# A change to a kernel

A Trainium2 kernel in raw Bass. Each change is traced through the code before it is run; then its result is given, and at the end why.

## The inputs

From the reference program:

~~~python
kernel_name = 'mk_cond_resid_d2_seqx_r2_b13ec0'
~~~

The reference program's inputs, by name, type and shape:

~~~text
x: float32 [8, 1024, 512]
cond_512: float32 [8, 256]
L0_cond_weight: float32 [512, 512]
L0_cond_bias: float32 [512]
L0_cond_affine_w: float32 [512, 256]
L0_cond_affine_b: float32 [512]
L1_cond_k_aff_w: float32 [512, 256]
L1_cond_k_aff_b: float32 [512]
L1_cond_k_w: float32 [512, 512]
L1_cond_k_b: float32 [512]
L1_cond_o_aff_w: float32 [512, 256]
L1_cond_o_aff_b: float32 [512]
L1_cond_o_w: float32 [512, 512]
L1_cond_o_b: float32 [512]
~~~

## The kernel

This version passes the check below. Parts that the changes do not touch are left out, as marked.

~~~python
from contextlib import ExitStack
import concourse.bass as bass
from concourse import mybir
F32 = mybir.dt.float32
F32R = mybir.dt.float32r
ALU = mybir.AluOpType
ACT = mybir.ActivationFunctionType
AX_X = mybir.AxisListType.X
P = 128
HEADS = 16
EPS = 1e-8
CLAMP = 256.0
DMA = 16
def build(nc, xT, condT, wT, affT, aff_b, lin_b, block_ones, token_mask, head_diag, dim_eye, outT):
    F, NT = xT.shape
    SD, B = condT.shape
    HD = F // HEADS
    KB = F // P
    SB = SD // P
    HR = P // HD
    T = 256
    N = NT // T
    PER_BATCH = NT // B // T
    R = P // HD
    TB = T // R
    TG = P // HEADS
    NG = T // TG
    QS = 8
    CT = 4
    PB = 512 // P
    NPB = QS // PB
    DEPTH = 4
    NX1 = DEPTH + 2
    FIRST_LOOP = DEPTH + 2
    NLB = 4
# ... lines 36 to 38 left out
    POOL_GROUPS = 3
    L0, K, O = range(3)
    assert HR == R == CT == 4 and TG == 8 and NG == 32 and TB == 2 * CT * QS
    xT_v = xT.rearrange("(k p) t -> p k t", p=P)
    outT_v = outT.rearrange("(k p) t -> p k t", p=P)
    with ExitStack() as ctx:
# ... lines 45 to 48 left out
        def sem(name):
            return ctx.enter_context(nc.semaphore(name))
# ... lines 51 to 55 left out
        demod = [sb(f"demod{l}", [KB, B]) for l in range(3)]
# ... lines 57 to 59 left out
        bias_sb = [sb(f"bias{l}", [KB]) for l in range(3)]
        cond_sb = sb("cond", [SB, HD])
        eps_sb = sb("eps", [1])
        tok_mask = sb("tok_mask", [TG])
        odd_mask = sb("odd_mask", [2])
        x_sb = sb("x", [2, KB, T])
        x1_sb = sb("x1", [NX1, KB, T])
        x_hi, x_lo = sb("x_hi", [2, KB, T], F32R), sb("x_lo", [2, KB, T], F32R)
        x1_hi, x1_lo = sb("x1_hi", [KB, T], F32R), sb("x1_lo", [KB, T], F32R)
        kx_sb = sb("kx", [2, KB, T])
        k_st = sb("k_st", [HEADS, TB])
        k_rhs = sb("k_rhs", [TB, HEADS])
        k_bd = sb("k_bd", [R, TB, HEADS])
        k_v = sb("k_v", [R, 2 * QS, HEADS])
        v_sb = sb("v", [2, NG, HD])
        sc = sb("sc", [NG, HEADS])
        mx = sb("mx", [NG])
        total = sb("total", [NG])
        rcp = sb("rcp", [NG])
        p_turned = sb("p_turned", [NG, HEADS])
        p_bd = sb("p_bd", [NG, TG, HEADS])
        y_sb = sb("y", [HEADS, 2, TB // 2])
# ... lines 82 to 94 stand in the diff
        v_dram = nc.dram_tensor("v_turned", (2, P, TB * HEADS), F32).ap()
        y_dram = nc.dram_tensor("y_turned", (2, F, T), F32).ap()
        def halves(t, a, b, n=2):
            names = [f"d{d}" for d in range(len(t.shape) - 1)]
            flat = t.rearrange(f"p {' '.join(names)} -> p ({' '.join(names)})")
            return [flat[:, h * a * b:(h + 1) * a * b].rearrange("p (a b) -> p a b", a=a) for h in range(n)]
        aff_v = [halves(t, SB, F, 1)[0] for t in (o_sb[:, 0], y_sb[:, :, :, :], yr_sb[:, :, :])]
        w_raw = halves(p_bd[:, :, :, :], KB, F) + halves(v_sb[:, :, :, :], KB, F, 1)
        w_sq = [halves(t, KB, F, 1)[0] for t in (x1_sb[:, 1:3], kx_sb[:, :], o_sb[:, :])]
        parts = (KB, 2, 2)
        lin_ps = ps("lin_ps", [NLB, 512])
        s_ps = ps("s_ps", [2, 512])
        y_ps = ps("y_ps", [NPB, 512])
        ld_w = [[sem(f"ld_w{l}_{h}") for h in range(parts[l])] for l in range(3)]
        ld_cond, ld_small = sem("ld_cond"), sem("ld_small")
        ld_aff = [sem(f"ld_aff{l}") for l in range(3)]
        ld_x = [sem(f"ld_x{i}") for i in range(2)]
        ld_x0 = [sem(f"ld_x0_{h}") for h in range(2)]
        v_out_landed, v_in_landed = sem("v_out_landed"), sem("v_in_landed")
        k_out_landed, k_in_landed = sem("k_out_landed"), sem("k_in_landed")
        y_out_landed, y_in_landed = sem("y_out_landed"), sem("y_in_landed")
        y_last_landed = [sem(f"y_last_landed{h}") for h in range(2)]
        st_o = [sem(f"st_o{i}") for i in range(2)]
        st_x = [sem(f"st_x{i}") for i in range(2)]
        g_eps, g_pad, g_warm, g_zero = sem("g_eps"), sem("g_pad"), sem("g_warm"), sem("g_zero")
        g_kbd, a_kbd, v_kbd = sem("g_kbd"), sem("a_kbd"), sem("v_kbd")
        v_odd = sem("v_odd")
        pe_style, v_stt, v_style = sem("pe_style"), sem("v_stt"), sem("v_style")
        v_ssq, a_wsq = sem("v_ssq"), sem("a_wsq")
        pe_norm, a_norm, v_nt, v_demod = sem("pe_norm"), sem("a_norm"), sem("v_nt"), sem("v_demod")
        a_whi, v_wlo = sem("a_whi"), sem("v_wlo")
        pe_lin, a_lin = sem("pe_lin"), sem("a_lin")
        a_xhi, v_xlo = sem("a_xhi"), sem("v_xlo")
        v_clip, v_x1 = sem("v_clip"), sem("v_x1")
        a_x1hi, v_x1lo = sem("a_x1hi"), sem("v_x1lo")
        v_krhs, v_v = sem("v_krhs"), sem("v_v")
# ... lines 131 to 140 stand in the diff
            return [(step, c)]
        def split_done(l, h):
            return sum(parts[:l]) + h + 1
        last = N - 1
        def pe_steps(i):
            return blocks(L0, i) + blocks(O, i - 4) + blocks(K, i) + one("pv", i - 2) + one("scores", i - 1)
        pe_program = (
            [("warm", WARM_STYLES)] + one("styles", L0) + [("warm", WARM_L0)] + [("lin", L0, 0, 0, 2)] + one("norms", L0)
            + blocks(L0, 0, [2]) + one("styles", K) + blocks(L0, 0, [3]) + blocks(L0, 1) + one("norms", K)
            + blocks(K, 0) + one("styles", O) + blocks(L0, 2) + blocks(K, 1) + one("norms", O) + blocks(L0, 3)
            + one("scores", 0)
            + blocks(K, 2) + blocks(L0, 4) + one("scores", 1) + one("pv", 0)
            + blocks(K, 3) + blocks(L0, 5) + one("scores", 2) + one("pv", 1)
            + blocks(K, 4) + blocks(O, 0) + one("scores", 3) + one("pv", 2)
            + blocks(K, 5) + blocks(O, 1) + one("scores", 4) + one("pv", 3))
# ... lines 156 to 163 stand in the diff
        for step in pe_program:
            if step[0] == "lin":
                l, c, m, *width = step[1:]
                for j in range(m, m + sum(width or [1])):
                    block_no[(l, c, j)] = len(block_no)
        def done(l, c, m):
            return block_no[(l, c, m)] + 1
        block = ctx.enter_context(nc.Block())
        @block.sync
        def _(sp):
            def load_first_x(h):
                ks = slice(h * KB // 2, (h + 1) * KB // 2)
                sp.dma_start(x_sb[:, 0, ks], xT_v[:, ks, 0:T]).then_inc(ld_x0[h], DMA)
            def load_x(c):
                if c >= 2:
                    sp.wait_ge(v_x1, 2 * (c - 1))
                sp.dma_start(x_sb[:, c % 2], xT_v[:, :, c * T:(c + 1) * T]).then_inc(ld_x[c % 2], DMA)
            def load_affine(l):
                sp.dma_start(aff_v[l], affT[l].rearrange("(s p) f -> p s f", p=P)).then_inc(ld_aff[l], DMA)
            def load_affine_bias(l):
                sp.dma_start(affb_sb[l][:], aff_b[l]).then_inc(ld_aff[l], DMA)
            def load_weights(l, h):
                ks = slice(h * KB // parts[l], (h + 1) * KB // parts[l])
                sp.dma_start(w_raw[l][:, ks], wT[l].rearrange("(k p) f -> p k f", p=P)[:, ks]).then_inc(
                    ld_w[l][h], DMA)
            def k_to_dram(c):
                sp.wait_ge(a_lin, done(K, c, KB - 1))
                if c >= 2:
                    sp.wait_ge(k_in_landed, DMA * HR * (c - 1))
                sp.dma_start(k_dram[c % 2].rearrange("(k p) t -> p k t", p=P), kx_sb[:, c % 2]).then_inc(
                    k_out_landed, DMA)
            def k_blocks_to_dram(c, ms):
                sp.wait_ge(k_in_landed, DMA * HR * (c - 1))
                for m in ms:
                    sp.wait_ge(a_lin, done(K, c, m))
                    sp.dma_start(k_dram[c % 2].rearrange("(k p) t -> p k t", p=P)[:, m], kx_sb[:, c % 2, m]
                                 ).then_inc(k_out_landed, DMA)
            def k_from_dram(c):
                sp.wait_ge(k_out_landed, DMA * k_transfers(c))
                if c:
                    sp.wait_ge(v_krhs, c)
# ... lines 205 to 209 left out
            def v_to_dram(c):
                sp.wait_ge(v_krhs, c + 1)
                if c >= 2:
                    sp.wait_ge(v_in_landed, DMA * CT * (c - 1))
                sp.dma_start(v_dram[c % 2], k_rhs[:, :, :].rearrange("p w n -> p (w n)")).then_inc(v_out_landed, DMA)
            def v_from_dram(c):
                sp.wait_ge(v_out_landed, DMA * (c + 1))
                if c:
                    sp.wait_ge(v_v, c)
                src = v_dram[c % 2].rearrange("(r d) (c s) -> d r c s", d=HD, c=CT)
                for ct in range(CT):
                    sp.dma_start(k_v[HD * ct:HD * (ct + 1)].rearrange("p r x n -> p r (x n)"),
                                 src[:, :, ct]).then_inc(v_in_landed, DMA)
            def y_to_dram(c, js=range(HR)):
                sp.wait_ge(a_y, 2 * (c + 1))
                if c >= 2:
                    sp.wait_ge(y_in_landed, DMA * (c - 1))
                for j in js:
                    sp.dma_start(y_dram[c % 2].rearrange("(n d) t -> d n t", d=HD)[:, :, j * TB:(j + 1) * TB],
                                 y_sb[HD * j:HD * (j + 1), :, :, :].rearrange("p n l s -> p n (l s)")
# ... lines 230 to 246 stand in the diff
                sp.dma_start(outT_v[:, ks, c * T:(c + 1) * T], sums_of(c)[:, ks]).then_inc(
                    st_x[c % 2] if c in (last - 3, last - 2) else st_o[c % 2], DMA)
            load_affine(L0)
            sp.dma_start(cond_sb[:, :, 0:B], condT.rearrange("(s p) b -> p s b", p=P)).then_inc(ld_cond, DMA)
            load_affine_bias(L0)
            for h in range(2):
# ... lines 253 to 256 left out
            for l in range(3):
                sp.dma_start(bias_sb[l][:], lin_b[l]).then_inc(ld_small, DMA)
            sp.dma_start(tok_mask[:], token_mask).then_inc(ld_small, DMA)
            for l in (K, O):
# ... lines 261 to 289 left out
            y_from_dram(1)
            k_from_dram(4)
            v_from_dram(3)
            y_to_dram(2)
            y_from_dram(2)
            store(0, 0, 1)
            v_to_dram(4)
            for i in range(FIRST_LOOP, last - 1):
                k_to_dram(i - 1)
                k_from_dram(i - 1)
                v_from_dram(i - 2)
                y_to_dram(i - 3)
                store(i - 5, 0, 1)
                y_from_dram(i - 3)
                load_x(i + 2)
                v_to_dram(i - 1)
            k_to_dram(last - 2)
            k_from_dram(last - 2)
            v_from_dram(last - 3)
# ... lines 309 to 342 stand in the diff
            pool.memset(p_turned[:, 0:TG, :], 0.0).then_inc(g_warm, 1)
            pool.memset(cond_sb[:, :, B:HD], 0.0).then_inc(g_pad, 1)
            for l in range(3):
                pool.memset(style_sq[l][:, :, B:HD], 0.0).then_inc(g_pad, 1)
            pool.memset(eps_sb[:, :], EPS).then_inc(g_eps, 1)
# ... lines 348 to 358 stand in the diff
                if l == K:
                    return x1_parts(c)
                return (x_hi[:, c % 2], x_lo[:, c % 2]) if l == L0 else (y_hi[:, c % 2], y_lo[:, c % 2])
            split = {L0: (a_xhi, v_xlo), K: (a_x1hi, v_x1lo), O: (a_yhi, v_ylo)}
            def linear(l, c, m, width=1):
                n = block_no[(l, c, m)]
                if n >= NLB:
                    pe.wait_ge(a_lin, n - NLB + 1)
# ... lines 367 to 369 left out
                for q, (k, w, r) in enumerate(passes):
# ... lines 371 to 378 left out
                    for j in range(width):
                        mm = pe.matmul(lin_ps[:, (n + j) % NLB, 0:T], w[:, k, (m + j) * P:(m + j + 1) * P], r[:, k, :],
                                       start=(q == 0), stop=(q == len(passes) - 1))
                        if q == len(passes) - 1:
                            mm.then_inc(pe_lin, 1)
            def warm(n):
                pe.wait_ge(g_warm, 1)
                idle = p_turned[:, 0:TG, :].rearrange("p g h -> p (g h)")
                for _ in range(n):
                    pe.matmul(s_ps[:, 0, 0:P], idle, idle, start=True, stop=True)
            def columns_turned(t, k):
                return t[:, k].rearrange("p (m j i) -> p j m i", j=4, i=HD)
            def styles(l):
# ... lines 392 to 395 left out
                for s in range(SB):
                    for j in range(4):
                        mm = pe.matmul(y_ps[HD * j:HD * (j + 1), 0, l * P:(l + 1) * P], cond_sb[:, s, :],
                                       columns_turned(aff_v[l], s)[:, j], start=(s == 0), stop=(s == SB - 1))
                mm.then_inc(pe_style, 1)
            def norms(l):
                pe.wait_ge(v_ssq, l + 1)
                pe.wait_ge(a_wsq, l + 1)
                pe.wait_ge(g_pad, l + 2)
                for k in range(KB):
                    for j in range(4):
                        mm = pe.matmul(y_ps[HD * j:HD * (j + 1), 1, l * P:(l + 1) * P], style_sq[l][:, k, :],
# ... lines 408 to 420 stand in the diff
                    for q in range(QS // 2):
                        for ct in range(CT):
                            w = (ct * 2 + x) * QS + 2 * q
                            mm = pe.matmul(s_ps[HD * ct:HD * (ct + 1), x, q * P:(q + 1) * P],
                                           k_rhs[:, w:w + 2].rearrange("p w n -> p (w n)"),
                                           k_bd[:, :, w:w + 2].rearrange("p r w n -> p r (w n)"),
                                           start=True, stop=True)
# ... lines 428 to 434 stand in the diff
                else:
                    pe.wait_ge(a_y, 2 * c)
                for q in range(QS):
                    for j in range(4):
                        hi, x = j // 2, j % 2
                        grp = ((x * QS // 2 + q // 2) * 2 + hi) * 2 + q % 2
                        mm = pe.matmul(y_ps[HD * j:HD * (j + 1), q // PB, (q % PB) * P:(q % PB + 1) * P],
                                       v_sb[:, c % 2, j * QS + q],
                                       p_bd[:, grp].rearrange("p t h -> p (t h)"), start=True, stop=True)
                mm.then_inc(pe_pv, 1)
            stages = {"warm": warm, "lin": linear, "styles": styles, "norms": norms, "scores": scores, "pv": pv}
# ... lines 446 to 448 left out
        def _(act):
            evacuated = []
            def evacuate(l, c, m, out):
                evacuated.append((l, c, m))
                assert done(l, c, m) == len(evacuated)
                act.wait_ge(pe_lin, done(l, c, m))
                b = c // PER_BATCH
                if c == 0 and m == 0:
                    act.wait_ge(v_demod, l + 1)
                src = lin_ps[:, block_no[(l, c, m)] % NLB, 0:T]
                if l == O:
                    src = src.rearrange("p (j l s) -> p j l s", j=4, l=2)
                act.activation(out, src, ACT.Identity, bias=bias_sb[l][:, m:m + 1],
                               scale=demod[l][:, m, b:b + 1]).then_inc(a_lin, 1)
# ... lines 463 to 469 left out
            def x_hi_of(c, h):
# ... lines 471 to 474 left out
                if c >= 2:
                    act.wait_ge(pe_lin, done(L0, c - 2, KB - 1))
                hi_part(L0, c, h, x_hi[:, c % 2], x_sb[:, c % 2], a_xhi)
            def weights_hi(l, h):
                ks = slice(h * KB // parts[l], (h + 1) * KB // parts[l])
                act.wait_ge(ld_w[l][h], DMA)
                act.activation(w_hi[l][:, ks], w_raw[l][:, ks], ACT.Copy).then_inc(a_whi, 1)
# ... lines 482 to 501 left out
            act.wait_ge(ld_small, DMA * SMALL)
            def x1_hi_of(c, h):
                if c and h == 0:
                    act.wait_ge(pe_lin, done(K, c - 1, KB - 1) if c < last else done(L0, last - 1, KB - 1))
                act.wait_ge(v_x1, 2 * c + h + 1)
                hi_part(K, c, h, x1_parts(c)[0], x1_sb[:, c % NX1], a_x1hi)
            def y_hi_of(c, h):
                if c == last:
                    act.wait_ge(y_last_landed[h], DMA)
                else:
                    act.wait_ge(y_in_landed, DMA * (c + 1))
                if c >= 2:
                    act.wait_ge(pe_lin, done(O, c - 2, KB - 1))
                hi_part(O, c, h, y_hi[:, c % 2], results_of(c), a_yhi)
            def even_scores(c):
                if c == 0:
                    act.wait_ge(v_wlo, split_done(O, 1))
                    act.wait_ge(v_odd, 1)
                else:
                    act.wait_ge(v_pt, c)
# ... lines 522 to 524 left out
            def evacuate_y(c, l):
                if c and l == 0:
                    act.wait_ge(y_out_landed, DMA * HR * c)
                act.wait_ge(pe_pv, c + 1)
# ... lines 529 to 531 left out
            def results_to_dram(c):
                act.wait_ge(a_y, 2 * (c + 1))
                act.wait_ge(y_in_landed, DMA * (c - 1))
                for j in range(HR // 2, HR):
                    act.dma_start(y_dram[c % 2].rearrange("(n d) t -> d n t", d=HD)[:, :, j * TB:(j + 1) * TB],
                                  y_sb[HD * j:HD * (j + 1), :, :, :].rearrange("p n l s -> p n (l s)")
                                  ).then_inc(y_out_landed, DMA)
            def exponentials(c):
                act.wait_ge(v_sub, c + 1)
                act.activation(sc[:], sc[:], ACT.Exp, scale=SCALE).then_inc(a_exp, 1)
            def spread_some(c, t):
                act.wait_ge(v_pt, c + 1)
                act.wait_ge(pe_pv, c)
                act.activation(p_bd[:, :, TG // 2 + t, :], p_turned[:], ACT.Copy,
                               scale=tok_mask[:, TG // 2 + t:TG // 2 + t + 1]).then_inc(a_pbd, 1)
            def copy_keys(c):
# ... lines 548 to 554 stand in the diff
                    act.wait_ge(v_out, 2 * (c - NX1 + 1))
                evacuate(L0, c, m, x1_sb[:, c % NX1, m])
            def k_out(c, m):
                if m == 0 and c >= 2:
                    act.wait_ge(k_out_landed, DMA * (c - 1))
                evacuate(K, c, m, kx_sb[:, c % 2, m])
            def o_out(c, m):
                if m == 0 and c in (last - 3, last - 2):
                    act.wait_ge(v_x1, 2 * (c + 3))
                elif m == 0 and c >= 2:
                    act.wait_ge(st_o[c % 2], DMA * (c // 2 if c < last - 1 else last // 2 - 1))
                evacuate(O, c, m, sums_of(c)[:, m].rearrange("p (l j s) -> p j l s", l=2, j=4))
            def act_steps(i):
                c0, c1, c2, c3, c4 = range(i, i - 5, -1)
                return [
                    (c2, even_scores), (c0, l0_out, 0), (c2, exponentials), (c0, l0_out, 1), (c0, l0_out, 2),
                    (c0, x1_hi_of, 0), (c0, l0_out, 3), (c4, o_out, 0), (c0, x1_hi_of, 1), (c2, spread_some, 0),
                    (c4, o_out, 1), (c2, spread_some, 1), (i + 1, x_hi_of, 0), (c4, o_out, 2), (c2, spread_some, 2),
                    (i + 1, x_hi_of, 1), (c4, o_out, 3), (c2, spread_some, 3), (c1, copy_keys), (c0, k_out, 0),
                    (c3, y_hi_of, 0), (c0, k_out, 1), (c3, y_hi_of, 1), (c0, k_out, 2), (c0, k_out, 3),
                    (c2, evacuate_y, 0), (c2, evacuate_y, 1)]
            act_head = [
# ... lines 577 to 581 left out
                (O, weights_squared), (3, x_hi_of, 0), (1, k_out, 0), (3, x_hi_of, 1), (1, k_out, 1), (1, k_out, 2),
                (1, k_out, 3), (O, roots), (2, x1_hi_of, 0), (2, x1_hi_of, 1), (0, copy_keys), (3, l0_out, 0),
                (3, l0_out, 1), (3, l0_out, 2), (3, l0_out, 3), (4, x_hi_of, 0), (4, x_hi_of, 1), (0, even_scores),
                (2, k_out, 0), (2, k_out, 1), (0, exponentials), (2, k_out, 2), (1, copy_keys), (2, k_out, 3),
                (3, x1_hi_of, 0), (3, x1_hi_of, 1), (0, spread_some, 0), (4, l0_out, 0), (0, spread_some, 1),
                (0, spread_some, 2), (4, l0_out, 1), (0, spread_some, 3), (4, l0_out, 2), (4, l0_out, 3),
                (5, x_hi_of, 0), (5, x_hi_of, 1), (1, even_scores), (0, evacuate_y, 0), (0, evacuate_y, 1),
                (3, k_out, 0), (1, exponentials), (2, copy_keys), (3, k_out, 1), (3, k_out, 2), (3, k_out, 3),
                (1, spread_some, 0), (4, x1_hi_of, 0), (1, spread_some, 1), (5, l0_out, 0), (4, x1_hi_of, 1),
                (1, spread_some, 2), (5, l0_out, 1), (1, spread_some, 3), (5, l0_out, 2), (5, l0_out, 3),
                (0, y_hi_of, 0), (0, y_hi_of, 1), (2, even_scores), (6, x_hi_of, 0), (6, x_hi_of, 1),
                (1, evacuate_y, 0), (1, evacuate_y, 1), (4, k_out, 0), (2, exponentials), (4, k_out, 1),
                (3, copy_keys), (4, k_out, 2), (2, spread_some, 0), (2, spread_some, 1), (4, k_out, 3),
                (2, spread_some, 2), (2, spread_some, 3), (5, x1_hi_of, 0), (5, x1_hi_of, 1), (0, o_out, 0),
                (0, o_out, 1), (0, o_out, 2), (0, o_out, 3), (3, even_scores), (2, evacuate_y, 0), (2, evacuate_y, 1),
                (3, exponentials), (1, y_hi_of, 0), (1, y_hi_of, 1), (5, k_out, 0), (5, k_out, 1),
                (3, spread_some, 0), (5, k_out, 2), (3, spread_some, 1), (5, k_out, 3), (3, spread_some, 2),
                (3, spread_some, 3), (4, copy_keys), (1, o_out, 0), (1, o_out, 1), (1, o_out, 2), (1, o_out, 3),
                (2, y_hi_of, 0), (2, y_hi_of, 1), (3, evacuate_y, 0), (3, evacuate_y, 1)]
            act_tail = [
                (last - 3, even_scores), (last, x_hi_of, 0), (last, x_hi_of, 1), (last - 1, l0_out, 0),
# ... lines 603 to 628 stand in the diff
        def _(dve):
            def lo_part(l, c, h, out, src, hi, made, raised):
                b = c // PER_BATCH
                dve.wait_ge(made, 2 * c + h + 1)
                for k in range(h * KB // 2, (h + 1) * KB // 2):
                    v = dve.scalar_tensor_tensor(out=out[:, k], in0=src[:, k], scalar=style[l][:, k, b:b + 1],
                                                 in1=hi[:, k], op0=ALU.mult, op1=ALU.subtract)
# ... lines 636 to 638 left out
            def x1_lo_of(c, h):
                lo_part(K, c, h, x1_parts(c)[1], x1_sb[:, c % NX1], x1_parts(c)[0], a_x1hi, v_x1lo)
            def y_lo_of(c, h):
                lo_part(O, c, h, y_lo[:, c % 2], results_of(c), y_hi[:, c % 2], a_yhi, v_ylo)
            def style_of(l):
                dve.wait_ge(pe_style, l + 1)
                dve.transpose(style_t[:].rearrange("p m b -> p (m b)"), y_ps[:, 0, l * P:(l + 1) * P]).then_inc(v_stt, 1)
                dve.wait_ge(v_stt, l + 1)
                dve.scalar_tensor_tensor(
                    out=style[l][:], in0=style_t[:, :, 0:B], scalar=GAIN[l],
                    in1=affb_sb[l][:].unsqueeze(2).to_broadcast([P, KB, B]),
                    op0=ALU.mult, op1=ALU.add).then_inc(v_style, 1)
                dve.wait_ge(v_style, l + 1)
                dve.tensor_tensor(style_sq[l][:, :, 0:B], style[l][:], style[l][:], ALU.mult).then_inc(v_ssq, 1)
            def weights_lo(l, h):
                ks = slice(h * KB // parts[l], (h + 1) * KB // parts[l])
                dve.wait_ge(a_whi, split_done(l, h))
                dve.tensor_tensor(w_lo[l][:, ks], w_raw[l][:, ks], w_hi[l][:, ks], ALU.subtract).then_inc(v_wlo, 1)
            def demod_of(l):
# ... lines 658 to 661 left out
                dve.reciprocal(demod[l][:], norm_t[:, :, 0:B]).then_inc(v_demod, 1)
# ... lines 663 to 672 left out
            dve.wait_ge(ld_small, DMA * SMALL)
            dve.tensor_reduce(out=odd_mask[:], in_=tok_mask[:].rearrange("p (a o) -> p o a", o=2), axis=AX_X,
                              op=ALU.add).then_inc(v_odd, 1)
            def turn_k(c):
                dve.wait_ge(k_in_landed, DMA * R * (c + 1))
# ... lines 678 to 682 left out
            def copy_last_keys(c):
                dve.wait_ge(v_krhs, c + 1)
                dve.tensor_copy(k_bd[HD:2 * HD, 1], k_rhs[HD:2 * HD]).then_inc(v_kbd, 1)
            def turn_v(c):
                if c == 0:
                    dve.wait_ge(a_wsq, 3)
                    dve.wait_ge(v_wlo, split_done(O, 1))
                dve.wait_ge(v_in_landed, DMA * CT * (c + 1))
                if c >= 2:
                    dve.wait_ge(pe_pv, c - 1)
# ... lines 693 to 696 left out
            def make_x1(c, h):
                x1h = x1_sb[:, c % NX1, h * half:(h + 1) * half]
                dve.wait_ge(a_lin, done(L0, c, (h + 1) * half - 1))
                dve.tensor_scalar(x1h, x1h, CLAMP, -CLAMP, ALU.min, ALU.max).then_inc(v_clip, 1)
                dve.wait_ge(v_clip, 2 * c + h + 1)
                dve.tensor_tensor(x1h, x1h, x_sb[:, c % 2, h * half:(h + 1) * half], ALU.add).then_inc(v_x1, 1)
            def merge_scores(c):
                dve.wait_ge(a_even, c + 1)
                odd = s_ps[:, :, :].rearrange("p x (g o n) -> p (x g) o n", o=2, n=HEADS)[:, :, 1]
                dve.scalar_tensor_tensor(out=sc[:], in0=odd, scalar=odd_mask[:, 1:2], in1=sc[:],
                                         op0=ALU.mult, op1=ALU.add).then_inc(v_sc, 1)
            def subtract_maxima(c):
                dve.wait_ge(v_sc, c + 1)
                dve.tensor_reduce(out=mx[:], in_=sc[:], axis=AX_X, op=ALU.max).then_inc(v_max, 1)
                dve.wait_ge(v_max, c + 1)
                dve.tensor_tensor(sc[:], sc[:], mx[:].unsqueeze(2).to_broadcast([P, NG, HEADS]),
                                  ALU.subtract).then_inc(v_sub, 1)
            def finish(c, h):
# ... lines 715 to 720 stand in the diff
                dve.tensor_reduce(out=total[:], in_=sc[:], axis=AX_X, op=ALU.add).then_inc(v_sum, 1)
                dve.wait_ge(v_sum, c + 1)
                dve.reciprocal(rcp[:], total[:]).then_inc(v_rcp, 1)
            def normalise(c):
                dve.wait_ge(v_rcp, c + 1)
# ... lines 726 to 740 stand in the diff
                c0, c1, c2, c3, c4 = range(i, i - 5, -1)
                return [
                    (c2, merge_scores), (c2, subtract_maxima), (c0, make_x1, 0), (c2, sums), (c2, normalise),
                    (c0, make_x1, 1), (c0, x1_lo_of, 0), (c0, x1_lo_of, 1), (c2, spread_probabilities), (c1, turn_k),
                    (c2, turn_v), (i + 1, x_lo_of, 0), (i + 1, x_lo_of, 1), (c4, finish, 0), (c4, finish, 1),
                    (c3, y_lo_of, 0), (c3, y_lo_of, 1)]
            dve_head = [
                (K, style_of), (0, make_x1, 0), (K, weights_lo, 0), (0, make_x1, 1), (0, x1_lo_of, 0),
                (K, weights_lo, 1), (0, x1_lo_of, 1), (1, make_x1, 0), (K, demod_of), (1, make_x1, 1),
                (2, x_lo_of, 0), (2, x_lo_of, 1), (O, style_of), (1, x1_lo_of, 0), (1, x1_lo_of, 1), (2, make_x1, 0),
                (O, weights_lo, 0), (2, make_x1, 1), (3, x_lo_of, 0), (3, x_lo_of, 1), (0, turn_k),
                (O, weights_lo, 1), (2, x1_lo_of, 0), (2, x1_lo_of, 1), (O, demod_of), (3, make_x1, 0),
                (3, make_x1, 1), (4, x_lo_of, 0), (4, x_lo_of, 1), (0, merge_scores), (0, subtract_maxima),
                (1, turn_k), (0, sums), (0, normalise), (0, turn_v), (0, spread_probabilities), (3, x1_lo_of, 0),
                (3, x1_lo_of, 1), (4, make_x1, 0), (4, make_x1, 1), (1, merge_scores), (1, subtract_maxima),
                (5, x_lo_of, 0), (5, x_lo_of, 1), (2, turn_k), (1, sums), (1, normalise), (1, turn_v),
                (1, spread_probabilities), (4, x1_lo_of, 0), (4, x1_lo_of, 1), (5, make_x1, 0), (5, make_x1, 1),
                (0, y_lo_of, 0), (0, y_lo_of, 1), (2, merge_scores), (2, subtract_maxima), (3, turn_k), (2, sums),
                (2, normalise), (2, turn_v), (2, spread_probabilities), (5, x1_lo_of, 0), (5, x1_lo_of, 1),
                (6, x_lo_of, 0), (6, x_lo_of, 1), (0, finish, 0), (0, finish, 1), (3, merge_scores),
                (3, subtract_maxima), (3, sums), (1, y_lo_of, 0), (1, y_lo_of, 1), (3, normalise), (4, turn_k),
                (3, turn_v), (3, spread_probabilities), (1, finish, 0), (1, finish, 1), (2, y_lo_of, 0),
                (2, y_lo_of, 1)]
# ... lines 764 to 782 stand in the diff
_LAYERS = (("L0_cond_weight", "L0_cond_affine_w", "L0_cond_affine_b", "L0_cond_bias"),
           ("L1_cond_k_w", "L1_cond_k_aff_w", "L1_cond_k_aff_b", "L1_cond_k_b"),
           ("L1_cond_o_w", "L1_cond_o_aff_w", "L1_cond_o_aff_b", "L1_cond_o_b"))
def kernel(**inputs):
    import numpy as np
    import concourse.bacc as bacc
    from concourse.bass_utils import run_bass_kernel_spmd
    x = np.asarray(inputs["x"])
    B, L, F = x.shape
    part = np.arange(P)
    cols = lambda v: np.ascontiguousarray(np.asarray(v).reshape(F // P, P).T)
    turned = lambda a: np.ascontiguousarray(np.asarray(a).T)
    arrays = {"xT": turned(x.reshape(B * L, F)), "condT": turned(inputs["cond_512"])}
    for l, (w, aw, ab, b) in enumerate(_LAYERS):
        arrays[f"wT{l}"], arrays[f"affT{l}"] = turned(inputs[w]), turned(inputs[aw])
        arrays[f"aff_b{l}"], arrays[f"lin_b{l}"] = cols(inputs[ab]), cols(inputs[b])
    HD = F // HEADS
    arrays["block_ones"] = (part[:, None] // HEADS == part[None, :] // HEADS).astype(np.float32)
    arrays["token_mask"] = (part[:, None] // HEADS == np.arange(P // HEADS)[None, :]).astype(np.float32)
# ... lines 802 to 805 left out
    outT = nc.dram_tensor("outT", (F, B * L), F32, kind="ExternalOutput").ap()
# ... lines 807 to 811 left out
~~~

## The check

Each version is built for the chip and then run in the instruction-level simulator with its race detector on. The run must end, and the outputs must be finite and agree with the reference within bounds. A version can fail by a data race, a semaphore race, a deadlock, NaN or inf, wrong values, a read of memory that it has not written, or a refusal by the build. The simulator fills memory that was never written with NaN and refuses most reads of bytes that still belong to an earlier tile. The race detector takes semaphore waits and drains, with what follows from them, as order. Queue order serves between TensorE's matmuls and transposes, except in the row-tile case below; on another engine it does not order a compute instruction's write after an earlier compute instruction's read, whatever the distance. It also counts as data races, when nothing orders them, two engines on one PSUM bank and 32-partition quadrant, reads included; two matmuls from different row tiles of one tiling mode into one bank and quadrant; and two Pool instructions in which different Q7 cores both read or both write the same 16 partitions, the cores being counted from each operand's start partition. A wait on an engine's compute instruction covers its earlier compute instructions. Most reads of SBUF or PSUM bytes last written under another tensor's name are refused, padding included.

## Change 1, to the kernel above

~~~diff
--- before.py
+++ after.py
@@ -82,13 +82,18 @@
         yr_sb = sb("yr", [KB, T])
         y_hi, y_lo = sb("y_hi", [2, KB, T], F32R), sb("y_lo", [2, KB, T], F32R)
         o_sb = sb("o", [2, KB, T])
-        yr_last = kx_sb[:, 1 - (N - 1) % 2]
         def x1_parts(c):
             return (x1_hi, x1_lo) if c < N - 1 else (x_hi[:, N % 2], x_lo[:, N % 2])
         def k_transfers(c):
             return c + 1 + (KB - 1) * max(c - N + 3, 0)
         def results_of(c):
-            return yr_sb if c < N - 1 else yr_last
+            return kx_sb[:, (c + 1) % 2] if c in (N - 3, N - 2) else yr_sb[:]
+        def pool_groups(c):
+            return POOL_GROUPS - max(c - N + 3, 0)
+        def spread_by(c):
+            return (3, 2, 3) if c >= N - 3 else (TG // 2, 0, TG // 2)
+        def spread_done(e, c):
+            return sum(spread_by(b)[e] for b in range(c + 1))
         def sums_of(c):
             return x_sb[:, c % 2] if c in (N - 4, N - 3) else o_sb[:, c % 2]
         k_dram = nc.dram_tensor("k_turned", (2, F, T), F32).ap()
@@ -131,10 +136,10 @@
         pe_s, a_even, v_sc = sem("pe_s"), sem("a_even"), sem("v_sc")
         v_max, v_sub, a_exp = sem("v_max"), sem("v_sub"), sem("a_exp")
         v_sum, v_rcp, v_prob, v_pt = sem("v_sum"), sem("v_rcp"), sem("v_prob"), sem("v_pt")
-        v_pbd, a_pbd = sem("v_pbd"), sem("a_pbd")
+        v_pbd, a_pbd, g_pbd = sem("v_pbd"), sem("a_pbd"), sem("g_pbd")
         pe_pv, a_y = sem("pe_pv"), sem("a_y")
         a_yhi, v_ylo = sem("a_yhi"), sem("v_ylo")
-        v_out = sem("v_out")
+        v_out, g_bias = sem("v_out"), sem("g_bias")
         def blocks(l, c, ms=range(KB)):
             return [("lin", l, c, m) for m in ms]
         def one(step, c):
@@ -156,8 +161,8 @@
         pe_program += [step for i in range(FIRST_LOOP, last - 1) for step in pe_steps(i)]
         pe_program += (
             blocks(L0, last - 1) + blocks(L0, last) + blocks(K, last - 1) + one("pv", last - 3) + one("scores", last - 2)
-            + blocks(K, last) + blocks(O, last - 5, [0, 1]) + one("scores", last - 1) + blocks(O, last - 5, [2, 3])
-            + one("pv", last - 2) + blocks(O, last - 4, [0]) + one("scores", last) + blocks(O, last - 4, [1, 2, 3])
+            + blocks(K, last) + blocks(O, last - 5, [0, 1, 2]) + one("scores", last - 1) + blocks(O, last - 5, [3])
+            + one("pv", last - 2) + blocks(O, last - 4, [0, 1, 2]) + one("scores", last) + blocks(O, last - 4, [3])
             + one("pv", last - 1) + blocks(O, last - 3) + one("pv", last) + blocks(O, last - 2) + blocks(O, last - 1)
             + blocks(O, last))
         block_no = {}
@@ -230,17 +235,24 @@
                                  ).then_inc(y_out_landed, DMA)
             def y_from_dram(c):
                 sp.wait_ge(y_out_landed, DMA * HR * (c + 1))
-                if c:
+                if c in (last - 2, last - 1):
+                    sp.wait_ge(k_out_landed, DMA * k_transfers(c + 1))
+                    sp.wait_ge(y_in_landed, DMA * c)
+                elif c:
                     sp.wait_ge(a_yhi, 2 * c)
                     sp.wait_ge(v_ylo, 2 * c)
-                sp.dma_start(yr_sb[:], y_dram[c % 2].rearrange("(k p) t -> p k t", p=P)).then_inc(y_in_landed, DMA)
+                sp.dma_start(results_of(c), y_dram[c % 2].rearrange("(k p) t -> p k t", p=P)).then_inc(y_in_landed, DMA)
             def last_y_from_dram():
                 sp.wait_ge(y_out_landed, DMA * HR * N)
-                sp.wait_ge(k_out_landed, DMA * k_transfers(last - 1))
+                sp.wait_ge(a_yhi, 2 * (last - 2))
+                sp.wait_ge(v_ylo, 2 * (last - 2))
                 for h in range(2):
                     ks = slice(h * KB // 2, (h + 1) * KB // 2)
-                    sp.dma_start(yr_last[:, ks], y_dram[last % 2].rearrange("(k p) t -> p k t", p=P)[:, ks]).then_inc(
+                    sp.dma_start(yr_sb[:, ks], y_dram[last % 2].rearrange("(k p) t -> p k t", p=P)[:, ks]).then_inc(
                         y_last_landed[h], DMA)
+            def store_last(m):
+                sp.wait_ge(v_out, 2 * last + m + 1)
+                sp.dma_start(outT_v[:, m, last * T:N * T], sums_of(last)[:, m]).then_inc(st_o[last % 2], DMA)
             def store(c, h, parts):
                 ks = slice(h * KB // parts, (h + 1) * KB // parts)
                 sp.wait_ge(v_out, 2 * c + 2 * (h + 1) // parts)
@@ -309,34 +321,33 @@
             y_to_dram(last - 4)
             store(last - 6, 0, 1)
             y_from_dram(last - 4)
-            k_blocks_to_dram(last - 1, [0])
             v_to_dram(last - 2)
-            k_blocks_to_dram(last - 1, range(1, KB))
+            k_blocks_to_dram(last - 1, range(KB))
+            v_from_dram(last - 2)
             k_from_dram(last - 1)
-            v_from_dram(last - 2)
             k_blocks_to_dram(last, range(KB))
             v_to_dram(last - 1)
             k_from_dram(last)
             y_to_dram(last - 3)
             v_from_dram(last - 1)
+            y_from_dram(last - 3)
             v_to_dram(last)
-            y_from_dram(last - 3)
             y_to_dram(last - 2)
+            store(last - 5, 0, 1)
+            y_from_dram(last - 2)
             v_from_dram(last)
-            y_from_dram(last - 2)
             y_to_dram(last - 1)
             y_from_dram(last - 1)
             y_to_dram(last, range(HR // 2))
-            store(last - 5, 0, 1)
+            last_y_from_dram()
             store(last - 4, 0, 1)
-            last_y_from_dram()
             store(last - 3, 0, 1)
             store(last - 2, 0, 1)
             store(last - 1, 0, 1)
-            for h in range(2):
-                store(last, h, 2)
+            for m in range(KB):
+                store_last(m)
             for b in range(2):
-                sp.wait_ge(st_o[b], DMA * (len(range(b, N, 2)) - 1 + (b == last % 2)))
+                sp.wait_ge(st_o[b], DMA * (len(range(b, N, 2)) - 1 + (KB - 1) * (b == last % 2)))
                 sp.wait_ge(st_x[b], DMA)
         @block.gpsimd
         def _(pool):
@@ -348,11 +359,29 @@
             pool.memset(k_bd[:, :, :, :], 0.0).then_inc(g_zero, 1)
             def spread_k(c):
                 pool.wait_ge(v_krhs, c + 1)
-                for r in range(POOL_GROUPS if c < last else 1):
+                for r in range(pool_groups(c)):
                     pool.tensor_copy(k_bd[HD * r:HD * (r + 1), r], k_rhs[HD * r:HD * (r + 1)]).then_inc(g_kbd, 1)
+            def spread_two(c):
+                pool.wait_ge(v_pt, c + 1)
+                pool.wait_ge(pe_pv, c)
+                for t in (TG // 2 - 1, TG // 2):
+                    pool.tensor_scalar(p_bd[:, :, t, :], p_turned[:], tok_mask[:, t:t + 1], None, ALU.mult
+                                       ).then_inc(g_pbd, 1)
+            def add_bias():
+                pool.wait_ge(ld_small, DMA * SMALL)
+                pool.wait_ge(a_x1hi, 2 * N)
+                pool.wait_ge(v_x1lo, 2 * N)
+                for m in range(KB):
+                    x1m = x1_sb[:, last % NX1, m]
+                    pool.tensor_scalar(x1m, x1m, bias_sb[O][:, m:m + 1], None, ALU.add).then_inc(g_bias, 1)
             pool.wait_ge(g_zero, 1)
-            for c in range(N):
+            for c in range(N - 1):
                 spread_k(c)
+            spread_two(last - 2)
+            spread_k(last)
+            spread_two(last - 1)
+            add_bias()
+            spread_two(last)
         @block.tensor
         def _(pe):
             def operands(l, c):
@@ -408,13 +437,11 @@
                                        columns_turned(w_sq[l], k)[:, j], start=(k == 0), stop=(k == KB - 1))
                 mm.then_inc(pe_norm, 1)
             def scores(c):
-                if c < last:
-                    pe.wait_ge(g_kbd, POOL_GROUPS * (c + 1))
-                    pe.wait_ge(a_kbd, (R - POOL_GROUPS) * (c + 1))
-                else:
-                    pe.wait_ge(g_kbd, POOL_GROUPS * last + 1)
+                by_pool = sum(pool_groups(b) for b in range(c + 1))
+                pe.wait_ge(g_kbd, by_pool)
+                pe.wait_ge(a_kbd, R * (c + 1) - by_pool - (c == last))
+                if c == last:
                     pe.wait_ge(v_kbd, 1)
-                    pe.wait_ge(a_kbd, (R - POOL_GROUPS) * last + 2)
                 if c:
                     pe.wait_ge(v_sc, c)
                 for x in range(2):
@@ -428,7 +455,9 @@
                 mm.then_inc(pe_s, 1)
             def pv(c):
                 pe.wait_ge(v_pbd, c + 1)
-                pe.wait_ge(a_pbd, TG // 2 * (c + 1))
+                pe.wait_ge(a_pbd, spread_done(2, c))
+                if c >= last - 2:
+                    pe.wait_ge(g_pbd, spread_done(1, c))
                 pe.wait_ge(v_v, c + 1)
                 if c == 0:
                     pe.wait_ge(a_norm, 3)
@@ -548,7 +577,7 @@
                 if c == 0:
                     act.wait_ge(g_zero, 1)
                 act.wait_ge(v_krhs, c + 1)
-                for r in range(POOL_GROUPS if c < last else 2, R):
+                for r in range(pool_groups(c) + (c == last), R):
                     act.activation(k_bd[HD * r:HD * (r + 1), r], k_rhs[HD * r:HD * (r + 1)], ACT.Copy).then_inc(a_kbd, 1)
             def l0_out(c, m):
                 if m == 0 and c >= NX1:
@@ -603,26 +632,24 @@
                 (last - 3, exponentials), (last - 1, l0_out, 1), (last - 1, l0_out, 2), (last - 1, x1_hi_of, 0),
                 (last - 1, l0_out, 3), (last - 1, x1_hi_of, 1), (last, l0_out, 0), (last, l0_out, 1),
                 (last, l0_out, 2), (last - 3, spread_some, 0), (last, l0_out, 3), (last - 3, spread_some, 1),
-                (last - 3, spread_some, 2), (last - 3, spread_some, 3), (last - 1, k_out, 0), (last, x1_hi_of, 0),
-                (last - 1, k_out, 1), (last - 1, k_out, 2), (last - 2, copy_keys), (last - 1, k_out, 3),
+                (last - 3, spread_some, 2), (last - 3, spread_some, 3), (last - 2, copy_keys), (last - 1, k_out, 0),
+                (last - 1, k_out, 1), (last - 1, k_out, 2), (last, x1_hi_of, 0), (last - 1, k_out, 3),
                 (last, x1_hi_of, 1), (last - 3, evacuate_y, 0), (last - 3, evacuate_y, 1), (last - 2, even_scores),
-                (last - 4, y_hi_of, 0), (last - 4, y_hi_of, 1), (last, k_out, 0), (last, k_out, 1),
-                (last - 2, exponentials), (last, k_out, 2), (last, k_out, 3), (last - 1, copy_keys),
-                (last - 5, o_out, 0), (last - 2, spread_some, 0), (last - 2, spread_some, 1),
-                (last - 2, spread_some, 2), (last - 1, even_scores), (last - 2, spread_some, 3), (last - 5, o_out, 1),
-                (last - 5, o_out, 2), (last - 1, exponentials), (last - 5, o_out, 3), (last, copy_keys),
-                (last - 2, evacuate_y, 0), (last - 2, evacuate_y, 1), (last - 1, spread_some, 0), (last, even_scores),
-                (last - 1, spread_some, 1), (last - 1, spread_some, 2), (last - 1, spread_some, 3),
-                (last - 3, y_hi_of, 0), (last - 3, y_hi_of, 1), (last, exponentials), (last - 4, o_out, 0),
-                (last - 4, o_out, 1), (last - 4, o_out, 2), (last - 4, o_out, 3), (last - 1, evacuate_y, 0),
-                (last - 1, evacuate_y, 1), (last, spread_some, 0), (last, spread_some, 1), (last, spread_some, 2),
-                (last, spread_some, 3), (last - 3, o_out, 0), (last - 3, o_out, 1), (last - 2, y_hi_of, 0),
-                (last - 2, y_hi_of, 1), (last - 3, o_out, 2), (last - 3, o_out, 3), (last, evacuate_y, 0),
-                (last, evacuate_y, 1), (last, results_to_dram), (last - 2, o_out, 0), (last - 2, o_out, 1),
-                (last - 1, y_hi_of, 0), (last - 1, y_hi_of, 1), (last - 2, o_out, 2), (last - 2, o_out, 3),
-                (last - 1, o_out, 0), (last - 1, o_out, 1), (last, y_hi_of, 0), (last, y_hi_of, 1),
-                (last - 1, o_out, 2), (last - 1, o_out, 3), (last, o_out, 0), (last, o_out, 1), (last, o_out, 2),
-                (last, o_out, 3)]
+                (last - 4, y_hi_of, 0), (last - 4, y_hi_of, 1), (last, k_out, 0), (last - 2, exponentials),
+                (last, k_out, 1), (last, k_out, 2), (last, k_out, 3), (last - 2, spread_some, 1),
+                (last - 5, o_out, 0), (last - 1, copy_keys), (last - 2, spread_some, 2), (last - 2, spread_some, 3),
+                (last - 1, even_scores), (last - 5, o_out, 1), (last - 5, o_out, 2), (last - 5, o_out, 3),
+                (last - 2, evacuate_y, 0), (last - 2, evacuate_y, 1), (last - 1, exponentials), (last - 4, o_out, 0),
+                (last, copy_keys), (last - 4, o_out, 1), (last - 4, o_out, 2), (last - 1, spread_some, 1),
+                (last, even_scores), (last - 1, spread_some, 2), (last - 1, spread_some, 3), (last - 4, o_out, 3),
+                (last - 3, y_hi_of, 0), (last - 3, y_hi_of, 1), (last - 1, evacuate_y, 0), (last - 1, evacuate_y, 1),
+                (last, exponentials), (last - 3, o_out, 0), (last - 3, o_out, 1), (last, spread_some, 1),
+                (last, spread_some, 2), (last, spread_some, 3), (last - 3, o_out, 2), (last - 3, o_out, 3),
+                (last, evacuate_y, 0), (last, evacuate_y, 1), (last, results_to_dram), (last - 2, y_hi_of, 0),
+                (last - 2, y_hi_of, 1), (last - 2, o_out, 0), (last - 2, o_out, 1), (last - 1, y_hi_of, 0),
+                (last - 1, y_hi_of, 1), (last - 2, o_out, 2), (last - 2, o_out, 3), (last - 1, o_out, 0),
+                (last - 1, o_out, 1), (last, y_hi_of, 0), (last, y_hi_of, 1), (last - 1, o_out, 2),
+                (last - 1, o_out, 3)]
             for c, step, *args in act_head + [s for i in range(FIRST_LOOP, last - 1) for s in act_steps(i)] + act_tail:
                 step(c, *args)
         @block.vector
@@ -715,6 +742,18 @@
                 oh = sums_of(c)[:, h * half:(h + 1) * half]
                 dve.wait_ge(a_lin, done(O, c, (h + 1) * half - 1))
                 dve.tensor_tensor(oh, oh, x1_sb[:, c % NX1, h * half:(h + 1) * half], ALU.add).then_inc(v_out, 1)
+            def finish_last(c, m):
+                if m == 0:
+                    dve.wait_ge(st_o[c % 2], DMA * (last // 2 - 1))
+                    dve.wait_ge(g_bias, KB)
+                dve.wait_ge(pe_lin, done(O, c, m))
+                turned = [t.rearrange("p (l j s) -> p j l s", l=2, j=4) for t in
+                          (sums_of(c)[:, m], x1_sb[:, c % NX1, m])]
+                dve.scalar_tensor_tensor(
+                    out=turned[0],
+                    in0=lin_ps[:, block_no[(O, c, m)] % NLB, 0:T].rearrange("p (j l s) -> p j l s", j=4, l=2),
+                    scalar=demod[O][:, m, c // PER_BATCH:c // PER_BATCH + 1], in1=turned[1],
+                    op0=ALU.mult, op1=ALU.add).then_inc(v_out, 1)
             half = KB // 2
             def sums(c):
                 dve.wait_ge(a_exp, c + 1)
@@ -726,15 +765,17 @@
                 dve.tensor_tensor(sc[:], sc[:], rcp[:].unsqueeze(2).to_broadcast([P, NG, HEADS]),
                                   ALU.mult).then_inc(v_prob, 1)
                 if c:
-                    dve.wait_ge(a_pbd, TG // 2 * c)
+                    dve.wait_ge(a_pbd, spread_done(2, c - 1))
                     dve.wait_ge(v_pbd, c)
+                    if c >= last - 1:
+                        dve.wait_ge(g_pbd, spread_done(1, c - 1))
                 dve.wait_ge(v_prob, c + 1)
                 dve.transpose(p_turned[:].rearrange("p g h -> p (g h)"),
                               sc[:].rearrange("p g h -> p (g h)")).then_inc(v_pt, 1)
             def spread_probabilities(c):
                 dve.wait_ge(v_pt, c + 1)
                 dve.wait_ge(pe_pv, c)
-                for t in range(TG // 2):
+                for t in range(spread_by(c)[0]):
                     v = dve.tensor_scalar(p_bd[:, :, t, :], p_turned[:], tok_mask[:, t:t + 1], None, ALU.mult)
                 v.then_inc(v_pbd, 1)
             def dve_steps(i):
@@ -764,19 +805,20 @@
             dve_tail = [
                 (last - 3, merge_scores), (last - 3, subtract_maxima), (last, x_lo_of, 0), (last, x_lo_of, 1),
                 (last - 1, make_x1, 0), (last - 3, sums), (last - 1, make_x1, 1), (last - 1, x1_lo_of, 0),
-                (last - 1, x1_lo_of, 1), (last - 3, normalise), (last - 3, spread_probabilities), (last, make_x1, 0),
-                (last - 2, turn_k), (last - 3, turn_v), (last, make_x1, 1), (last, x1_lo_of, 0), (last, x1_lo_of, 1),
+                (last - 1, x1_lo_of, 1), (last - 3, normalise), (last - 3, spread_probabilities), (last - 2, turn_k),
+                (last - 3, turn_v), (last, make_x1, 0), (last, make_x1, 1), (last, x1_lo_of, 0), (last, x1_lo_of, 1),
                 (last - 2, merge_scores), (last - 2, subtract_maxima), (last - 4, y_lo_of, 0), (last - 4, y_lo_of, 1),
-                (last - 1, turn_k), (last - 2, sums), (last - 2, normalise), (last - 2, turn_v),
-                (last - 2, spread_probabilities), (last - 1, merge_scores), (last - 1, subtract_maxima),
-                (last, turn_k), (last, copy_last_keys), (last - 1, sums), (last - 1, normalise),
-                (last - 1, spread_probabilities), (last, merge_scores), (last, subtract_maxima), (last - 1, turn_v),
-                (last - 3, y_lo_of, 0), (last - 3, y_lo_of, 1), (last, sums), (last, normalise),
-                (last, spread_probabilities), (last, turn_v), (last - 2, y_lo_of, 0), (last - 2, y_lo_of, 1),
-                (last - 5, finish, 0), (last - 5, finish, 1), (last - 4, finish, 0), (last - 4, finish, 1),
-                (last - 1, y_lo_of, 0), (last - 1, y_lo_of, 1), (last - 3, finish, 0), (last - 3, finish, 1),
-                (last - 2, finish, 0), (last, y_lo_of, 0), (last, y_lo_of, 1), (last - 2, finish, 1),
-                (last - 1, finish, 0), (last - 1, finish, 1), (last, finish, 0), (last, finish, 1)]
+                (last - 2, sums), (last - 2, normalise), (last - 1, turn_k), (last - 2, spread_probabilities),
+                (last - 2, turn_v), (last - 5, finish, 0), (last - 5, finish, 1), (last - 1, merge_scores),
+                (last - 1, subtract_maxima), (last, turn_k), (last, copy_last_keys), (last - 1, sums),
+                (last - 1, normalise), (last - 1, spread_probabilities), (last - 1, turn_v), (last, merge_scores),
+                (last, subtract_maxima), (last - 3, y_lo_of, 0), (last - 3, y_lo_of, 1), (last, sums),
+                (last, normalise), (last, spread_probabilities), (last, turn_v), (last - 2, y_lo_of, 0),
+                (last - 2, y_lo_of, 1), (last - 4, finish, 0), (last - 4, finish, 1), (last - 1, y_lo_of, 0),
+                (last - 1, y_lo_of, 1), (last - 3, finish, 0), (last - 3, finish, 1), (last - 2, finish, 0),
+                (last, y_lo_of, 0), (last, y_lo_of, 1), (last - 2, finish, 1), (last - 1, finish, 0),
+                (last - 1, finish, 1), (last, finish_last, 0), (last, finish_last, 1), (last, finish_last, 2),
+                (last, finish_last, 3)]
             for c, step, *args in dve_head + [s for i in range(FIRST_LOOP, last - 1) for s in dve_steps(i)] + dve_tail:
                 step(c, *args)
 SMALL = 3 + 1
~~~

### Trace

1. Hunks in order.
- Helpers: `yr_last` goes. `results_of` maps last-2 and last-1 to `kx_sb[:, (c + 1) % 2]`. `pool_groups`, `spread_by` and `spread_done` are new.
- Semaphores `g_pbd`, `g_bias`.
- PE tail: O(last-5), O(last-4) blocks move around `scores`.
- SP: `y_from_dram` waits, `last_y_from_dram` into `yr_sb`, `store_last`, tail order, final `st_o` count.
- Pool: `spread_k` groups, `spread_two` on `p_bd`, `add_bias` on `x1_sb`.
- PE `scores` and `pv` waits.
- ACT: `copy_keys` range, tail order, no `o_out` for last.
- DVE: `finish_last`, `normalise` waits, `spread_by(c)[0]`, tail order.

2. Key counts. `pool_groups` gives 3 up to last-2, 2 at last-1, 1 at last. ACT copies r=3, then r=2,3 at last-1, then `range(1 + 1, 4)` = 2,3 at last, and DVE copies r=1. PE waits `R * (c + 1) - by_pool - (c == last)`. At last that is 4N - by_pool - 1, equal to ACT's total. All four groups are covered once.

3. Is r=2 at last-1, now written by ACT, ordered after Pool's earlier write? ACT waits `v_krhs` c+1. The middle of `turn_k` is left out, but the rewritten `k_rhs` was a PE operand of `scores(c-1)`, which had waited on `g_kbd`; the same handover already serves r=1,2 at last. Nothing printed breaks it.

4. Probability spread. For c >= last-2, DVE writes t=0,1,2, Pool writes `(TG // 2 - 1, TG // 2)` = 3,4, and ACT's `spread_some` 1,2,3 writes 5,6,7. The tail lists exactly three `spread_some` calls for each of last-2, last-1, last, and four for last-3. `spread_done(2, c)` is 4 each, then 3 each. `spread_done(1, c)` gives 2, 4, 6. Every plane is written and counted.

5. Can Pool overwrite `p_bd` while PE reads it, or DVE overwrite `p_turned` while Pool reads it? Pool waits `pe_pv` c, so pv(c-1) is finished; that pv had waited for DVE's and ACT's earlier writes of planes 3 and 4. DVE's transpose waits `g_pbd` for c-1 from last-1 on; at last-2 Pool has no earlier reader. `tok_mask` reaches Pool through `v_pt`, since DVE waited `ld_small`. Both directions close.

6. Pool core ownership. `spread_k` starts at 32r and `spread_two` at 0, so cores differ per partition, but their tensors are disjoint: `k_rhs`/`k_bd` against `p_turned`/`tok_mask`/`p_bd`. `add_bias` uses full partitions of `x1_sb`, in place. The earlier full write of `k_bd` is fenced by `pool.wait_ge(g_zero, 1)`. No shared bytes between different cores. All operands are SBUF, as the Trainium skill's PSUM page requires of GpSimd.

7. `add_bias` rewrites `x1_sb[last % 6]`. Its readers are x1_hi and x1_lo of last, then the finish. Pool waits `a_x1hi` and `v_x1lo` at 2N, both complete totals, and `ld_small` for the bias. `finish_last` waits `g_bias` 4. The value is acc*demod + (x1 + bias), the old sum regrouped.

8. `finish_last` geometry. T=256, so j=4, l=2, s=32. PSUM is read as (j l s); output and x1 as (l j s) turned to (j l s), which is what `o_out` did. Output steps are 32, 128, 1: three free dimensions. Only `in0` is in PSUM, within the one-PSUM-tensor rule of the Trainium skill's PSUM page. Is `demod[O]` ordered? ACT waited `v_demod`, raised `a_lin`, PE waited that, and DVE waits `pe_lin`; this closes.

9. Banks. `linear` waits `a_lin` at n-3. The last four blocks need at most total-4 evacuations, exactly those ACT still makes. The last four occupy four different banks and nothing reuses them, so DVE reading bank m while PE writes m+1 is clean. ACT's evacuation order is K last-1, K last, O last-5 to last-1, equal to PE's, so the assertion holds.

10. Output buffer. `o_sb[last % 2]` was last used by last-4, because last-2 uses `x_sb`. With last odd, stores of that parity up to last-4 number (last-3)/2 = last//2 - 1, the waited value. `store_last(m)` waits 2*last + m + 1, and DVE raises four after 2*last. The final count, length - 1 + 3, covers last's four DMAs and omits last-2.

11. `kx_sb` reuse. y(last-2) goes to slot (last-1)%2, whose K blocks have `k_transfers(last-1)` = last + 3 transfers; y(last-1) goes to slot last%2 with last + 7. Could K(last)'s increments satisfy the first wait? No: SP already ran `k_from_dram(last)`, which waits the full `k_transfers(last)`.

12. `y_in_landed` with loads in flight: SP waits `DMA * c` before issuing y(last-2) and y(last-1), so ACT's wait of DMA*(c+1) cannot be filled by a later load. Last y into `yr_sb` waits `a_yhi` and `v_ylo` 2*(last-2), i.e. last-3 consumed, the final earlier tenant. `y_dram` halves: y_to(last) waits DMA*(last-1), so last-2 has been read. ACT's stores of last follow `evacuate_y(last)`, which waits y_out at 64*last, so SP's lower waits stay unambiguous.

13. Deadlock, first part. `copy_keys(last-2)` now precedes `k_out(last-1, 0)`: it needs turn_k(last-2), fed by `k_from_dram(last-2)` and DVE's spread(last-3), none needing K(last-1). make_x1(last) follows turn_v(last-3), whose v load is already issued. K(last) then runs. `k_from_dram(last-1)` now follows `v_from_dram(last-2)`, which needs turn_v(last-3) only.

14. Middle. DVE's finish(last-5) needs ACT's `o_out(last-5, 1..3)`, behind even_scores(last-1). That needs scores(last-1), after O(last-5, 0..2) on PE, with keys from turn_k(last-1), placed before finish, and merge(last-2), also before. O(last-5,3) needs only K(last,3) evacuated. It closes. ACT's evacuate_y(last-2) needs y_to(last-3), behind `k_from_dram(last)`, which needs turn_k(last-1) and k_out(last): both earlier. scores(last) comes after O(last-4, 0..2), freed by o_out(last-5, 0..2); its keys need Pool's spread_k(last), behind spread_two(last-2), which needs normalise(last-2) and pv(last-3).

15. End. pv(last-1) needs spread_two(last-1) and turn_v(last-1), whose load waits turn_v(last-2). y_hi(last-3) gets its load after `v_from_dram(last-1)`. pv(last) needs `g_pbd` 6, behind `add_bias`, whose waits are long met. `v_from_dram(last)` is behind store(last-5) and y_from(last-2), needing finish(last-5) and evacuate_y(last-2), both done. evacuate_y(last) needs y_to(last-1), which needs evacuate_y(last-1) only. `last_y_from_dram` precedes store(last-4), so y_hi(last) does not wait on that store; finish(last-4) stands before y_lo(last-1). finish_last then has its store landed. No cycle.

16. v transfers: v_to(last) waits v_in 64*(last-1) with v(last-1) in flight, but that load was issued only after turn_v(last-2), which waited the same count. Unambiguous.

17. Weighing: no fault found. The riskiest new access is y(last-2) landing in `kx_sb`, closed by `sp.wait_ge(k_out_landed, DMA * k_transfers(c + 1))`; next is Pool's in-place bias, closed by the two 2N waits. Residual risk lies in the left-out lines of `turn_k` and `turn_v`. The forecast is a pass.

Verdict before the run: it passes the check (chance of passing: 88 in 100).

### Result

The version was refused by the build.

~~~text
AssertionError: scalar_tensor_tensor: in1 lowers to [[6144, 128], [32, 4], [128, 2], [1, 32]], which has 3 free dimensions of more than one element; the compiler back end takes at most two besides the partition dimension (contiguous dimensions merge: slice or rearrange the operand so that they do, or issue one scalar_tensor_tensor per outer index) (the compiler back end: "ScalarTensorTensor instruction requires 2D or 3D inputs")
  line 850, in kernel: build(nc, d["xT"], d["condT"], three("wT"), three("affT"), three("aff_b"), three("lin_b"),
  line 655, in build: @block.vector
  line 823, in _: step(c, *args)
  line 752, in finish_last: dve.scalar_tensor_tensor(
~~~

## Trying a fix

The build refuses the `scalar_tensor_tensor` in `finish_last`: its `in1` has three free dimensions, and the instruction takes two besides the partitions. The row step 6144 is `NX1 * KB * T` = 6 * 4 * 256, so `in1` is the `x1_sb` operand. The new line `turned = [...]` views 256 columns stored as (l j s) in the order j, l, s, giving steps 32, 128, 1 with counts 4, 2, 32. No neighbouring pair merges. The output has the same steps, so it would be refused too. `o_out` used that order in an `activation`, not in this instruction. A repair must issue one instruction per outer index. Fixing l needs two: output and `in1` become 128 contiguous columns, the PSUM input steps 64 and 1. Fixing j would need four. No other printed `scalar_tensor_tensor` has such an operand.

~~~diff
--- before.py
+++ after.py
@@ -748,11 +748,13 @@
                     dve.wait_ge(g_bias, KB)
                 dve.wait_ge(pe_lin, done(O, c, m))
-                turned = [t.rearrange("p (l j s) -> p j l s", l=2, j=4) for t in
+                turned = [t.rearrange("p (l j s) -> p l j s", l=2, j=4) for t in
                           (sums_of(c)[:, m], x1_sb[:, c % NX1, m])]
-                dve.scalar_tensor_tensor(
-                    out=turned[0],
-                    in0=lin_ps[:, block_no[(O, c, m)] % NLB, 0:T].rearrange("p (j l s) -> p j l s", j=4, l=2),
-                    scalar=demod[O][:, m, c // PER_BATCH:c // PER_BATCH + 1], in1=turned[1],
-                    op0=ALU.mult, op1=ALU.add).then_inc(v_out, 1)
+                src = lin_ps[:, block_no[(O, c, m)] % NLB, 0:T].rearrange("p (j l s) -> p l j s", j=4, l=2)
+                for l in range(2):
+                    v = dve.scalar_tensor_tensor(
+                        out=turned[0][:, l], in0=src[:, l],
+                        scalar=demod[O][:, m, c // PER_BATCH:c // PER_BATCH + 1], in1=turned[1][:, l],
+                        op0=ALU.mult, op1=ALU.add)
+                v.then_inc(v_out, 1)
             half = KB // 2
             def sums(c):
~~~

Each instruction now has at most two free dimensions, (j, s), on all three operands, and the two cover l = 0 and 1 with the same element pairing. Only the second raises `v_out`, so each block still counts one and `store_last` still waits for both writes, since a wait on the later covers the earlier. The halves are disjoint. The remaining risk is a race or deadlock in the reordered tail that the refused build hid; the printed waits show none. Chance of passing: 84 in 100.

The patched version failed with a data race.

~~~text
RaceCondition: Serialization hazard (Pool instruction with Q7 core 0 reading SBUF partitions 32-47 then Pool instruction with Q7 core 2 reading SBUF partitions 32-47): the earlier instruction is Pool instruction #103 and engine Pool is only synchronized with Pool instructions through #101 when the current instruction issues; two Q7 cores both reading, or both writing, the same 16 SBUF partitions at the same time can corrupt data and hang the Pool engine (seen on trn2 hardware). Make the Pool engine wait for the earlier instruction's completion before it issues the current one.
Earlier instruction:
I-1237 :  PL TensorCopy out=[dt.float32@k_bd_set+132096:[[4096, 32], [1, 1024]]] in=[dt.float32@k_rhs_set+32768:[[1024, 32], [1, 1024]]]  update:S[g_kbd]++1
Current instruction:
[cut]
~~~

### A second try, on top of the first

The first refusal is gone: the build accepts `finish_last`, and a race that it hid now shows. The earlier instruction, #103, is a copy of `spread_k` with r = 1: its output offset 132096 is 32 * 4096 + 1024, so it starts at partition 32 and core 0 reads 32-47. The current instruction is cut; core 2 on those partitions means a start at 0, as in `spread_two`. The new Pool order puts `spread_two(last - 2)` behind `spread_k(last - 1)`, whose two copies are #102 and #103, with no wait for them. Separate tensors do not help, since the rule goes by partition. The repair here waits for the full `g_kbd` count there. Later neighbours need none: `spread_k(last)` copies only r = 0, from partition 0, like `spread_two` and `add_bias`.

~~~diff
--- before.py
+++ after.py
@@ -378,4 +378,5 @@
             for c in range(N - 1):
                 spread_k(c)
+            pool.wait_ge(g_kbd, sum(pool_groups(b) for b in range(N - 1)))
             spread_two(last - 2)
             spread_k(last)
~~~

Pool itself raises `g_kbd` in each earlier copy, so the waited total, 3 * (N - 2) + 2, is reached without another engine and adds no deadlock. It covers #103 and every earlier copy with r = 1 or 2. The one later increment comes from `spread_k(last)`, ordered after the wait. All Pool work from there starts at partition 0. What remains is a further tail race or wrong count that this stop hid. Chance of passing: 84 in 100.

The patched version passed the check.

The run confirms that both patches together pass the check; the patched version was not run on a chip. The `g_kbd` wait cures the hazard and gives up only the overlap of `spread_two(last - 2)` with the end of `spread_k(last - 1)`. The first forecast's "the printed waits show none" was false: none of them ordered that Pool pair. The first patch, run alone, removed the refusal but not the race; the second was not run without the first. The first try's "must issue one instruction per outer index" was too strong: leaving the turn to an `activation`, as before the change, is another repair. For the check, no other place needed mending.

## Why change 1 failed

Two rules decide. By the build's message, `scalar_tensor_tensor` takes at most two free dimensions; before the change `o_out` made the turn in an `activation`, and `finish` added unturned operands. By the check, two Pool instructions may not have different Q7 cores read, or write, the same 16 partitions unordered. Before the change, each `spread_k` copy with a given r started at the same partition, and the `g_zero` wait fenced the memset.

On a chip. The build refuses this version, so no program exists and nothing reaches a chip.

The trace in hindsight. Step 8 went wrong. It wrote "Output steps are 32, 128, 1: three free dimensions" and went on to the PSUM input rule, as if `scalar_tensor_tensor` accepted what the `activation` of `o_out` accepts. Nothing in those steps merges, so the limit of this instruction had to be asked about.

Step 6 closed wrongly too. It named the different start partitions and then accepted "disjoint" tensors, but the check goes by partitions and cores, not by shared bytes. The `v_pt` and `pe_pv` waits in `spread_two` do not cover the `spread_k(last - 1)` copies just before it on the Pool queue. The run of the first patch reported the copy with r = 1 against an instruction whose text is cut; core 2 on partitions 32-47 and the Pool order point to `spread_two(last - 2)`, and the version with a wait between the two passed.

To carry over. When a layout turn moves from a ScalarE `activation` into a VectorE `scalar_tensor_tensor`, write out each operand's steps and counts, merge the contiguous ones, and compare what remains with that instruction's limit of two free dimensions. When two Pool instructions start at different partitions, compare the partitions that each Q7 core serves, whatever the tensors, and look for a wait between them.
